# A change to a kernel

A Trainium2 kernel in Tile for eight cores. Each change is traced through the code before it is run; then its result is given, and at the end why.

## The inputs

From the reference program:

~~~python
kernel_name = 'mk_prb_d2_jaxref_r8_5742ad'
~~~

The reference program's inputs, by name, type and shape, before any split over the cores:

~~~text
L0_attn_X: bfloat16 [2, 1024, 512]
L0_attn_Wq: bfloat16 [512, 512]
L0_attn_Wk: bfloat16 [512, 128]
L0_attn_Wv: bfloat16 [512, 128]
L0_attn_Wo: bfloat16 [512, 512]
L0_ffn_W: bfloat16 [512, 512]
L0_ffn_bias: bfloat16 [512]
L0_ffn_A: bfloat16 [16, 16, 512]
L0_ffn_Bf: bfloat16 [16, 512, 16]
L0_ffn_coeffs: bfloat16 [16]
L0_ffn_scales: bfloat16 [16]
L1_attn_bv_q: bfloat16 [4, 128]
L1_attn_bv_k: bfloat16 [4, 128]
L1_attn_bv_v: bfloat16 [4, 128]
L1_ffn_router_w: bfloat16 [512, 16]
L1_ffn_router_b: bfloat16 [16]
L1_ffn_router_bias: bfloat16 [16]
L1_ffn_ew1: bfloat16 [16, 512, 128]
L1_ffn_eb1: bfloat16 [16, 128]
L1_ffn_ew2: bfloat16 [16, 512, 128]
L1_ffn_eb2: bfloat16 [16, 128]
L1_ffn_ew3: bfloat16 [16, 128, 512]
L1_ffn_eb3: bfloat16 [16, 512]
L1_ffn_sw1: bfloat16 [512, 256]
L1_ffn_sb1: bfloat16 [256]
L1_ffn_sw2: bfloat16 [512, 256]
L1_ffn_sb2: bfloat16 [256]
L1_ffn_sw3: bfloat16 [256, 512]
L1_ffn_sb3: bfloat16 [512]
~~~

## The kernel

This version passes the check below. Parts that the changes do not touch are left out, as marked.

~~~python
from contextlib import ExitStack
import ml_dtypes
import numpy as np
import concourse.bass as bass
from concourse import mybir
F32 = mybir.dt.float32
BF16 = mybir.dt.bfloat16
I32 = mybir.dt.int32
ALU = mybir.AluOpType
ACTF = mybir.ActivationFunctionType
AX = mybir.AxisListType
GROUPS = [list(range(8))]
NEG = -1.0e30
SHIFT = 300.0
def input_shard_spec():
    eight = ("core_a", "core_b", "hbm")
    return {"L0_ffn_W": (eight, None), "L0_ffn_Bf": (None, eight, None)}
def _tables():
    j = np.arange(64)
    inv = 1.0 / 10000.0 ** (np.arange(8, dtype=np.float32) / 8)
    rope = np.zeros((8, 2, 128, 32), np.float32)
    small = np.zeros((8, 2, 128, 16), np.float32)
    diag = np.zeros((8, 128, 32), np.float32)
    p = np.arange(128)
    for r in range(8):
        for g in range(2):
# ... lines 27 to 33 left out
            key = np.tile(np.arange(8), 2)
# ... lines 35 to 60 left out
def kernel(tc, ins, outs):
# ... lines 62 to 66 left out
    ET = mybir.EngineType
    with ExitStack() as ctx:
        cst = ctx.enter_context(tc.tile_pool(name="cst", bufs=1))
        wk = ctx.enter_context(tc.tile_pool(name="wk", bufs=2))
        pp = ctx.enter_context(tc.tile_pool(name="pp", bufs=5))
        psS = ctx.enter_context(tc.tile_pool(name="psS", bufs=2, space=bass.MemoryType.PSUM))
        psM = ctx.enter_context(tc.tile_pool(name="psM", bufs=2, space=bass.MemoryType.PSUM))
        psO = ctx.enter_context(tc.tile_pool(name="psO", bufs=1, space=bass.MemoryType.PSUM))
        psY = ctx.enter_context(tc.tile_pool(name="psY", bufs=1, space=bass.MemoryType.PSUM))
        ctx.enter_context(tc.manual_schedule(engines={ET.PE, ET.DVE, ET.Activation, ET.SP, ET.Pool}))
        pid = nc.sync.partition_id()
        def sb(shape, dt, name, tag=None, bufs=1):
            return cst.tile(shape, dt, name=name, tag=tag or name, bufs=bufs)
        early = tc.tile_pool(name="early", bufs=1)
        ea = early.__enter__()
        late = []
        def eb(shape, dt, name, tag=None, bufs=1):
            return ea.tile(shape, dt, name=name, tag=tag or name, bufs=bufs)
        def lb(shape, dt, name, tag=None, bufs=1):
            if not late:
                early.__exit__(None, None, None)
                late.append(ctx.enter_context(tc.tile_pool(name="late", bufs=1, reuse_waits="tile")))
            return late[0].tile(shape, dt, name=name, tag=tag or name, bufs=bufs)
        def mtile(shape, dt):
            return psM.tile(shape, dt, name="m", tag="m")
        heavy = []
        def load(out_ap, in_ap, depth=None):
            ins_ = sp.dma_start(out=out_ap, in_=in_ap)
            if depth:
                if len(heavy) >= depth:
                    tc.add_manual_dep(
                        ins_.ins, heavy[-depth].ins.name,
                        mybir.DependencyInfo(mybir.DependencyClass.Sync, mybir.DependencyReason.DATA), reason="queue depth")
                heavy.append(ins_)
            return ins_
# ... lines 102 to 109 left out
        def load_x(g):
            for b in range(2):
                sp.dma_start(
                    out=xq[g][64 * b : 64 * b + 64, :], in_=xr[bass.ds(pid, 1), b, 64 * g : 64 * g + 64, :].rearrange("o i d -> (o i) d"))
# ... lines 114 to 134 left out
        def clear_kq(g):
            dve.memset(ks[g][:], 0.0)
            dve.memset(ks[g][:, :, 16:17], 1.0)
            dve.memset(qs[g][:], 0.0)
        def clear_v(g, eng):
            eng.memset(vp[g][:], 0.0)
            eng.memset(vp[g][:, :, :, :, 16:17], 1.0)
# ... lines 142 to 145 left out
        def warm(n):
            wp = psS.tile([128, 2, 512], F32, name="S", tag="S")
            for i in range(n):
                pe.matmul(wp[:, i % 2, :], wz[:, 0:128], wz[:], start=True, stop=True, skip_group_check=True)
        def dm(n, place="Y"):
            wp = (psY if place == "Y" else psO).tile([128, 512], F32, name="dm", tag=place)
            for i in range(n):
                pe.matmul(wp[:], wz[:, 0:128], wz[:], start=True, stop=True, skip_group_check=True)
# ... lines 154 to 178 left out
        def ln_bn(x_ap, name):
            st = wk.tile([128, 6], F32, name=name + "_st")
            dve.bn_stats(out=st[:], in_=x_ap)
            return st
        def ln_rs(st, name):
            mv = wk.tile([128, 2], F32, name=name + "_mv")
            dve.bn_aggr(out=mv[:], in_=st[:])
            ve = wk.tile([128, 1], F32, name=name + "_ve")
            dve.tensor_scalar(out=ve[:], in0=mv[:, 1:2], scalar1=1e-5, scalar2=None, op0=ALU.add)
            rs = wk.tile([128, 1], F32, name=name + "_rs")
            pool.tensor_tensor(out=rs[:], in0=ve[:], in1=nhalf[:], op=ALU.pow)
            return mv, rs
        def ln_stats(x_ap, name):
            return ln_rs(ln_bn(x_ap, name), name)
        def ln_apply(x_ap, out_ap, mv, rs):
            dve.tensor_scalar(out=out_ap, in0=x_ap, scalar1=mv[:, 0:1], scalar2=rs[:], op0=ALU.subtract, op1=ALU.mult)
        def xn_transpose(g):
            tp = mtile([128, 4, 128], BF16)
            xv = xn[g][:].rearrange("p (c k) -> p k c", k=4)
            for c in range(4):
                pe.transpose(tp[:, c, :], xv[:, c, :], ident[:])
            act.copy(out=xnT[g][:], in_=tp[:])
        def do_rope(src, n, g, outs4, name, hold=None):
            cosA = rope[:, 32 * g : 32 * g + 16]
            sinA = rope[:, 32 * g + 16 : 32 * g + 32]
            t1 = ea.tile([128, n, 16], F32, name=name + "_t1", tag="rt1", bufs=2)
            t2 = ea.tile([128, n, 16], F32, name=name + "_t2", tag="rt2", bufs=2)
            s3 = src.rearrange("p (h d) -> p h d", d=16)
            dve.tensor_tensor(out=t1[:], in0=s3, in1=cosA.unsqueeze(1).to_broadcast([128, n, 16]), op=ALU.mult)
            dve.tensor_tensor(out=t2[:, :, 0:8], in0=s3[:, :, 8:16], in1=sinA[:, 0:8].unsqueeze(1).to_broadcast([128, n, 8]), op=ALU.mult)
            dve.tensor_tensor(out=t2[:, :, 8:16], in0=s3[:, :, 0:8], in1=sinA[:, 8:16].unsqueeze(1).to_broadcast([128, n, 8]), op=ALU.mult)
            if hold is not None:
                hold.append(lambda: outs4(t1, t2))
                return
            outs4(t1, t2)
        def kv_proj(g):
            kv = mtile([128, 2, 128], F32)
            for n in range(2):
                for c in range(4):
                    pe.matmul(kv[:, n, :], xnT[g][:, c, :], wkv[:, n, c, :], start=(c == 0), stop=(c == 3))
            return kv
        def k_rope(g, kv):
            def fin(t1, t2):
                dve.tensor_tensor(out=ks[g][:, :, 0:16], in0=t1[:], in1=t2[:], op=ALU.add)
            do_rope(kv[:, 0, :], 8, g, fin, "rk")
            act.copy(out=vown[g][:], in_=kv[:, 1, :])
        def k_transpose(g):
            tp = mtile([128, 2, 128], BF16)
            for h in range(2):
                pe.transpose(tp[:, h, :], ks[g][:, 4 * h : 4 * h + 4, :].rearrange("p k d -> p (k d)"), ident[:])
            act.copy(out=kown[g][:], in_=tp[:])
        def kv_gather(g):
            with tc.collective(replica_groups=GROUPS, shared_outs=[kg[g][:], vg[g][:]], sems=2) as cc:
                i1 = cc.remote_dma_broadcast_einops(
                    kg[g][:].rearrange("p r h i -> p r (h i)"), kown[g][:].rearrange("p h i -> p (h i)"),
                    remote_sem=cc.sems[0], repeat="R p f -> S p R f")
                i2 = cc.remote_dma_broadcast_einops(
                    vg[g][:], vown[g][:], remote_sem=cc.sems[1], repeat="R (k r) f -> S (R r) k f", sizes={"r": 16})
                cc.wait_inc(cc.sems[0], i1, acquire=[kg[g][:]])
                cc.wait_inc(cc.sems[1], i2, acquire=[vg[g][:]])
        def k_unpack(g, b, hs=(0, 1)):
            for h in hs:
                dve.tensor_copy(
                    out=kr[g][:, b, h].rearrange("p k r i -> p r k i"),
                    in_=kg[g][:, :, h, 64 * b : 64 * b + 64].rearrange("p r (k i) -> p r k i", k=4))
        def v_unpack(g):
            dve.tensor_copy(
                out=vp[g][:, :, :, :, 0:16].rearrange("p b k h d -> p (b k) h d"),
                in_=vg[g][:].rearrange("p k (h d) -> p k h d", d=16))
        def q_transpose(g, dst, h, eng):
            tp = mtile([128, 4, 128], BF16)
            for gg in range(4):
                pe.transpose(tp[:, gg, :], qs[g][:, h, gg, :, :].rearrange("p s d -> p (s d)"), ident[:])
            if eng is act:
                act.copy(out=dst[:, h], in_=tp[:])
            else:
                dve.tensor_copy(out=dst[:, h], in_=tp[:])
        def q_proj(g):
            qp = (psO, psY)[g].tile([128, 512], F32, name="qp", tag="OY"[g])
            for c in range(4):
                pe.matmul(qp[:], xnT[g][:, c, :], wq[:, c, :], start=(c == 0), stop=(c == 3))
            return qp
        def q_rope(g, qp, hold=None):
            def fin(t1, t2):
                for h in range(2):
                    o4 = qs[g][:, h, :, :, 0:16].rearrange("p g s d -> p s g d")
                    a4 = t1[:, 16 * h : 16 * h + 16, :].rearrange("p (s g) d -> p s g d", s=4)
                    b4 = t2[:, 16 * h : 16 * h + 16, :].rearrange("p (s g) d -> p s g d", s=4)
                    dve.tensor_tensor(out=o4, in0=a4, in1=b4, op=ALU.add)
            do_rope(qp[:], 32, g, fin, "rq", hold)
        def first_keys():
            for s in range(4):
                rows = slice(32 * s, 32 * s + 32)
                dve.tensor_copy(
                    out=kz[rows, :, s, :].rearrange("p h (b r) -> p h b r", b=2),
                    in_=kg[0][rows, :, :, :].rearrange("p r h (b i) -> p h b r i", b=2)[:, :, :, :, 0])
        def shift_scores(g):
            S = mtile([128, 8, 64], F32)
            pe.matmul(
                S[:].rearrange("p a (s k) -> p (a s) k", s=4), ident[:],
                maskb[:, 16 * g : 16 * g + 16].unsqueeze(1).to_broadcast([128, 32, 16]),
                start=True, stop=False, skip_group_check=True)
            for hg in range(8):
                pe.matmul(
                    S[:, hg, :], qT0[g][:, hg // 4, hg % 4, :], kz[:, hg // 4].rearrange("p s k -> p (s k)"),
                    start=False, stop=True, skip_group_check=True)
            return S
        def shift_write(g, h, S):
            hs = slice(4 * h, 4 * h + 4)
            dve.tensor_reduce(
                out=cmax[g][:, hs], in_=S[:, hs].rearrange("p a (s k) -> p a s k", s=4), axis=AX.X, op=ALU.max)
            dve.tensor_scalar(
                out=qs[g][:, h, :, :, 16], in0=cmax[g][:, hs], scalar1=SHIFT, scalar2=-1.0, op0=ALU.add, op1=ALU.mult)
# ... lines 292 to 308 left out
        def ffn_a():
            wps = mtile([128, 2], F32)
            for c in range(2):
                pe.matmul(wps[:, c : c + 1], er[:, c * 128 : (c + 1) * 128], cwf[:], start=True, stop=True)
            dve.tensor_copy(out=wer[:], in_=wps[:])
        def ffn_b():
            tpb = mtile([128, 2, 64], BF16)
            for c in range(2):
                pe.transpose(tpb[:, c, :], bfs[:, 8 * c : 8 * c + 8, :].rearrange("o e r -> o (e r)"), ident[0:64, 0:64])
            for c in range(2):
                dve.tensor_scalar(out=bft[:, c, :], in0=tpb[:, c, :], scalar1=wer[:, c : c + 1], scalar2=None, op0=ALU.mult)
# ... lines 320 to 338 left out
        def ffn_x(g, half):
            fp = mtile([128, 256], F32)
            cs = slice(256 * half, 256 * half + 256)
            for c in range(4):
                pe.matmul(fp[:].rearrange("p (r o) -> p r o", r=4), xnT[g][:, c, :], wfg[:, 4 * half : 4 * half + 4, c, :], start=(c == 0), stop=(c == 3))
            dve.tensor_tensor(out=xF[g][:, cs], in0=fp[:], in1=xF[g][:, cs], op=ALU.add)
# ... lines 345 to 388 left out
        D = 4
# ... lines 390 to 415 left out
        for ep in range(8):
# ... lines 417 to 426 left out
        def bind_0():
            dve.scalar_tensor_tensor(
                out=ab[:], in0=bvT[:].rearrange("p n h -> p (n h)"), scalar=-1.0, in1=bvT[:].rearrange("p n h -> p (n h)"), op0=ALU.mult, op1=ALU.max)
        def bind_a():
            ap_ = mtile([128, 12], F32)
            pe.matmul(ap_[:], onesq[:], ab[:], start=True, stop=True)
            dve.tensor_copy(out=al[:].rearrange("p n h -> p (n h)"), in_=ap_[:])
            sg = eb([128, 2, 4], F32, "sg")
            dve.tensor_scalar(out=sg[:], in0=bvT[:, 0:2, :], scalar1=0.0, scalar2=2.0, op0=ALU.is_ge, op1=ALU.mult)
            dve.tensor_scalar(out=sg[:], in0=sg[:], scalar1=-1.0, scalar2=None, op0=ALU.add)
            qk2 = eb([128, 4], F32, "qk2")
            cst_scale = float(128.0**-0.5 * 4.0 * 0.5 / (128.0 * 128.0))
            dve.tensor_tensor(out=qk[:], in0=sg[:, 0, :], in1=sg[:, 1, :], op=ALU.mult)
            dve.tensor_tensor(out=qk2[:], in0=al[:, 0, :], in1=al[:, 1, :], op=ALU.mult)
            dve.scalar_tensor_tensor(out=qk[:], in0=qk[:], scalar=cst_scale, in1=qk2[:], op0=ALU.mult, op1=ALU.mult)
        def bind_b():
            sgv = eb([128, 512], F32, "sgv")
            dve.tensor_scalar(out=sgv[:], in0=bvB[:], scalar1=0.0, scalar2=2.0, op0=ALU.is_ge, op1=ALU.mult)
            alv = eb([128, 4], F32, "alv")
            dve.tensor_scalar(out=alv[:], in0=al[:, 2, :], scalar1=0.5 / 128.0, scalar2=None, op0=ALU.mult)
            dve.scalar_tensor_tensor(
                out=vbB[:], in0=sgv[:].rearrange("p (h d) -> p h d", h=4), scalar=-1.0,
                in1=alv[:].unsqueeze(2).to_broadcast([128, 4, 128]), op0=ALU.add, op1=ALU.mult)
# ... lines 450 to 455 left out
        def q0w(G, k):
            q0 = 16 * (k - 4 * G) if k >= 4 * G else 0
            return q0, 64 - q0
        def offsets(u):
            offs = [0]
            for b, h, k in u["items"]:
                offs.append(offs[-1] + 4 * q0w(u["G"], k)[1])
            return offs
        def unit_s(u):
            G, sp2 = u["G"], u["sp2"]
            offs = offsets(u)
            S = psS.tile([128, 2, 512], F32, name="S", tag="S")
            for n, (b, h, k) in enumerate(u["items"]):
                q0, w = q0w(G, k)
                for s2 in range(2):
                    s = 2 * sp2 + s2
                    pe.matmul(
                        S[:, s2, offs[n] : offs[n + 1]].rearrange("p (g w) -> p g w", g=4),
                        kr[k // 4][32 * s : 32 * s + 32, b, h, k % 4, :, :].rearrange("p r i -> p (r i)"),
                        qT[G][32 * s : 32 * s + 32, h, :, 64 * b + q0 : 64 * b + 64],
                        start=True, stop=True, skip_group_check=True)
            tag = "P4" if u["shared"] else "P"
            P = pp.tile([128, 2, 512], BF16, name=tag, tag=tag, bufs=2 if u["shared"] else 5)
# ... lines 479 to 481 left out
            while n < len(u["items"]):
                b, h, k = u["items"][n]
                m = n + 1
                if k >= 4 * G:
                    q0, w = q0w(G, k)
                    while m < len(u["items"]) and u["items"][m][2] == k:
                        m += 1
                    v = P[:, :, offs[n] : offs[m]].rearrange("p s (g w) -> p s g w", w=w)[:, :, :, 0:16]
                    Pl[id(u)] = dve.tensor_tensor(out=v, in0=v, in1=mD.unsqueeze(1).unsqueeze(1).to_broadcast([128, 2, 4 * (m - n), 16]), op=ALU.min)
                n = m
        def pair_pv(pair, bsel, last=False):
            G = pair[0]["G"]
            offs = offsets(pair[0])
            O = Ot[(G, bsel)]
            first = True
            for n, (b, h, k) in enumerate(pair[0]["items"]):
                if b != bsel:
                    continue
                q0, w = q0w(G, k)
                for u in pair:
                    P = Pt[id(u)]
                    for s2 in range(2):
                        s = 2 * u["sp2"] + s2
                        m = pe.matmul(
                            O[32 * s : 32 * s + 32, h, :, q0:64], vp[k // 4][:, b, k % 4, 4 * h + s, :],
                            P[:, s2, offs[n] : offs[n + 1]].rearrange("p (g w) -> p g w", g=4),
                            start=(h == 0 and k == 0), stop=last, skip_group_check=True)
                        if first:
                            tc.add_manual_dep(
                                m.ins, Pl[id(pair[-1])].ins.name,
                                mybir.DependencyInfo(mybir.DependencyClass.Sync, mybir.DependencyReason.DATA), reason="four column tiles together")
                            first = False
        def o_copy(G, b):
            if G not in oT:
                oT[G] = sb([128, 2, 4, 2, 64], BF16, f"oT{G}")
            dve.tensor_copy(out=oT[G][:, :, :, b, :], in_=Ot[(G, b)][:])
        def norm_steps(G):
            hold = {}
            def a():
                tp = mtile([128, 2, 4, 128], BF16)
                for h in range(2):
                    for g in range(4):
                        pe.transpose(tp[:, h, g, :], oT[G][:, h, g].rearrange("p b i -> p (b i)"), ident[:])
                t5 = tp[:].rearrange("p h g (s d) -> p (h g) s d", s=4)
                rd = wk.tile([128, 8, 4], F32, name="rd")
                dve.reciprocal(out=rd[:], in_=t5[:, :, :, 16])
                On = wk.tile([128, 512], BF16, name="On", bufs=1)
                for h in range(2):
                    dve.tensor_tensor(
                        out=On[:, 256 * h : 256 * h + 256].rearrange("p (s g d) -> p g s d", s=4, g=4), in0=t5[:, 4 * h : 4 * h + 4, :, 0:16],
                        in1=rd[:, 4 * h : 4 * h + 4].unsqueeze(3).to_broadcast([128, 4, 4, 16]), op=ALU.mult)
                hold["On"] = On
            def t():
                onT = wk.tile([128, 4, 128], BF16, name="onT", bufs=1)
                tq = mtile([128, 4, 128], BF16)
                for c in range(4):
                    pe.transpose(tq[:, c, :], hold["On"][:, c * 128 : (c + 1) * 128], ident[:])
                dve.tensor_copy(out=onT[:], in_=tq[:])
                hold["t"] = onT
            def p(half):
                cs = slice(256 * half, 256 * half + 256)
                px = mtile([128, 256], F32)
                for c in range(4):
                    pe.matmul(px[:], hold["t"][:, c, :], wo[:, c, cs], start=(c == 0), stop=(c == 3))
                if half == 0:
                    hold["st"] = wk.tile([128, 2, 6], F32, name="ln1_st")
                dve.tensor_tensor(out=x1[G][:, cs], in0=px[:], in1=xF[G][:, cs], op=ALU.add)
                dve.bn_stats(out=hold["st"][:, half, :], in_=x1[G][:, cs])
            return dict(a=a, t=t, p0=lambda: p(0), p1=lambda: p(1), hold=hold)
        k1r, v1g, p1h = {}, {}, []
        def layer1_steps(G):
            hd = {}
            if G == 0:
                p1h.append(lb([128, 8, 2, 4, 64], BF16, "p1"))
            p1 = p1h[0]
            def ln():
                hd["st"] = ln_rs(L[G]["hold"]["st"], "ln1")
            def ap():
                xn1 = wk.tile([128, 512], BF16, name="xn1")
                ln_apply(x1[G][:], xn1[:], *hd["st"])
                hd["xn1"] = xn1
            def trp():
                x1P = lb([128, 4, 128], BF16, f"x1P_{G}")
                tp = mtile([128, 4, 128], BF16)
                xv = hd["xn1"][:].rearrange("p (c k) -> p k c", k=4)
                for c in range(4):
                    pe.transpose(tp[:, c, :], xv[:, c, :], ident[:])
                dve.tensor_copy(out=x1P[:], in_=tp[:])
                hd["x1P"] = x1P
            def tr():
                xn1 = hd["xn1"]
                x1T = lb([128, 4, 128], BF16, f"x1T_{G}")
                tp = mtile([128, 4, 128], BF16)
                for c in range(4):
                    pe.transpose(tp[:, c, :], xn1[:, c * 128 : (c + 1) * 128], ident[:])
                act.copy(out=x1T[:], in_=tp[:])
                v1 = lb([128, 512], BF16, f"v1_{G}")
                dve.tensor_tensor(out=v1[:], in0=xn1[:], in1=vbB[:].rearrange("p h d -> p (h d)"), op=ALU.mult)
                hd["v1"] = v1
                hd["x1T"] = x1T
                k1g = lb([128, 8, 4, 128], BF16, f"k1g_{G}", "kA", 1)
                v1g[G] = lb([128, 8, 512], BF16, f"v1g_{G}")
                hd["k1g"] = k1g
                v1 = hd["v1"]
                with tc.collective(replica_groups=GROUPS, shared_outs=[k1g[:], v1g[G][:]], sems=2) as cc:
                    i1 = cc.remote_dma_broadcast_einops(
                        k1g[:].rearrange("p r h i -> p r (h i)"), x1T[:].rearrange("p h i -> p (h i)"),
                        remote_sem=cc.sems[0], repeat="R p f -> S p R f")
                    i2 = cc.remote_dma_broadcast_einops(
                        v1g[G][:], v1[:], remote_sem=cc.sems[1], repeat="R (k r) f -> S (R r) k f", sizes={"r": 16})
                    cc.wait_inc(cc.sems[0], i1, acquire=[k1g[:]])
                    cc.wait_inc(cc.sems[1], i2, acquire=[v1g[G][:]])
            def q1_scale():
                q1T = lb([128, 4, 128], BF16, f"q1T_{G}")
                hd["q1T"] = q1T
                for h in range(4):
                    dve.tensor_scalar(out=q1T[:, h, :], in0=hd["x1T"][:, h, :], scalar1=qk[:, h : h + 1], scalar2=None, op0=ALU.mult)
            def unpack(h, eng):
                if h == 0:
                    k1r[G] = lb([128, 4, 2, 4, 8, 16], BF16, f"k1r_{G}")
                k1g = hd["k1g"]
                for b in range(2):
                    o = k1r[G][:, h, b].rearrange("p k r i -> p r k i")
                    i = k1g[:, :, h, 64 * b : 64 * b + 64].rearrange("p r (k i) -> p r k i", k=4)
                    if eng is act:
                        act.copy(out=o, in_=i)
                    else:
                        eng.tensor_copy(out=o, in_=i)
            def router_a():
                lg = mtile([128, 16], F32)
                for c in range(4):
                    pe.matmul(lg[:], hd["x1P"][:, c, :], rw[:, c, :], start=(c == 0), stop=False)
                pe.matmul(lg[:], ident[:], rbB[:, 0, :], start=False, stop=True)
                mx = wk.tile([128, 1], F32, name="mx")
                dve.tensor_reduce(out=mx[:], in_=lg[:], axis=AX.X, op=ALU.max, negate=True)
                ex = wk.tile([128, 16], F32, name="ex")
                sm = wk.tile([128, 1], F32, name="sm")
                act.activation(out=ex[:], in_=lg[:], func=ACTF.Exp, bias=mx[:], accum_out=sm[:])
                hd["ex"], hd["sm"] = ex, sm
            def router_b():
                rs = wk.tile([128, 1], F32, name="rsm")
                dve.reciprocal(out=rs[:], in_=hd["sm"][:])
                sc = wk.tile([128, 16], F32, name="sc")
                dve.scalar_tensor_tensor(out=sc[:], in0=hd["ex"][:], scalar=rs[:], in1=rbB[:, 1, :], op0=ALU.mult, op1=ALU.add)
                dve.tensor_reduce(out=gm[G][:, 0:4], in_=sc[:].rearrange("p (g e) -> p g e", g=4), axis=AX.X, op=ALU.max)
                g8 = wk.tile([128, 8], F32, name="g8")
                dve.max(out=g8[:], in_=gm[G][:])
                pen = wk.tile([128, 4], F32, name="pen")
                dve.tensor_scalar(out=pen[:], in0=gm[G][:, 0:4], scalar1=g8[:, 1:2], scalar2=NEG, op0=ALU.is_lt, op1=ALU.mult)
                mk = wk.tile([128, 16], F32, name="mk")
                dve.tensor_tensor(
                    out=mk[:].rearrange("p (g e) -> p g e", g=4), in0=sc[:].rearrange("p (g e) -> p g e", g=4),
                    in1=pen[:].unsqueeze(2).to_broadcast([128, 4, 4]), op=ALU.add)
                e8 = wk.tile([128, 8], F32, name="e8")
                dve.max(out=e8[:], in_=mk[:])
                sel = wk.tile([128, 16], BF16, name="sel")
                dve.tensor_scalar(out=sel[:], in0=mk[:], scalar1=e8[:, 1:2], scalar2=None, op0=ALU.is_ge)
                dve.scalar_tensor_tensor(out=gt[G][:, 0:16], in0=mk[:], scalar=e8[:, 1:2], in1=sc[:], op0=ALU.is_ge, op1=ALU.mult)
                hd["sel"] = sel
            def slots_a():
                cp = mtile([1, 16], F32)
                pe.matmul(cp[:], ones[:], hd["sel"][:], start=True, stop=True)
                key = sb([1, 16], F32, f"key{G}")
                dve.scalar_tensor_tensor(out=key[:], in0=cp[:], scalar=0.5, in1=iota[:], op0=ALU.is_gt, op1=ALU.mult)
                v8 = wk.tile([1, 8], F32, name="v8")
                dve.max(out=v8[:], in_=key[:])
                ix = sb([1, 8], mybir.dt.uint32, f"ix{G}")
                dve.max_index(out=ix[:], in_max=v8[:], in_values=key[:])
                hd["ix"], hd["key"], hd["v8"] = ix, key, v8
                hd["e"] = {}
            def slots_b():
                more = sb([1, 1], I32, f"more{G}")
                dve.tensor_scalar(out=more[:], in0=hd["v8"][0:1, 7:8], scalar1=0.5, scalar2=None, op0=ALU.is_gt)
                hd["more"] = more
            def load_slots(base):
                ix = hd["ix"] if base == 0 else hd["ix2"]
                _, vals = nc.values_load_multi_w_load_instructions(
                    ix[0:1, :], engines=[ET.PE], min_val=0, max_val=15,
                    skip_runtime_bounds_check_because="position found by max_index in a row of 16")
                hd["e"][base] = list(vals)
            def gates(base):
                es = hd["e"][base]
                gp = mtile([128, 8], F32)
                for j in range(8):
                    pe.matmul(gp[:, j : j + 1], idhalf[:], gt[G][:, bass.ds(es[j], 1)], start=(j == 0), stop=True, skip_group_check=True)
                gs = wk.tile([128, 8], F32, name="gs", tag=f"gs{base}", bufs=1)
                dve.tensor_copy(out=gs[:], in_=gp[:])
                hd[("gs", base)] = gs
            def yinit():
                tg = mtile([32, 128], BF16)
                pe.transpose(tg[:], gt[G][:], ident[:])
                gT = wk.tile([32, 128], BF16, name="gT")
                dve.tensor_copy(out=gT[:], in_=tg[:])
                hd["gT"] = gT
            def yinit2():
                yw = 512 // len(hd["Y"])
                for j, Y in enumerate(hd["Y"]):
                    pe.matmul(Y[:], hd["gT"][:], b3[:, j * yw : j * yw + yw], start=False, stop=False, skip_group_check=True)
            def moe_p(base, ep, e):
                if e == 0:
                    if G == 1 and base == 0 and ep % 2:
                        p = psS.tile([128, 2, 512], F32, name="S", tag="S")[:, 0, :].rearrange("p (n e i) -> p n e i", e=2, n=2)
                    else:
                        p = mtile([128, 2, 2, 128], F32)[:]
                    hd[("p", base, ep)] = p
                    for j in range(2):
                        if base is None:
                            pe.matmul(p[:, j], ones1[:], btile[:, 16:18, j, :], start=(j == 0), stop=False, skip_group_check=True)
                        else:
                            bt = btile[:, bass.ds(hd["e"][base][2 * ep + j], 1), :, :].rearrange("p o n i -> p (o n) i")
                            pe.matmul(p[:, :, j, :], ones1[:], bt, start=(j == 0), stop=False, skip_group_check=True)
                p = hd[("p", base, ep)]
                if base is None:
                    for c in (0, 1) if e == 0 else (2, 3):
                        pe.matmul(
                            p.rearrange("p n e i -> p n (e i)"), hd["x1P"][:, c, :], sw12[:, :, c, :], start=False, stop=(c == 3), skip_group_check=True)
                else:
                    for c in range(4):
                        rt = w12[:, bass.ds(hd["e"][base][2 * ep + e], 1), :, c, :].rearrange("p o n i -> p (o n) i")
                        pe.matmul(p[:, :, e, :], hd["x1P"][:, c, :], rt, start=False, stop=(c == 3), skip_group_check=True)
            def moe_t(base, ep):
                th = wk.tile([128, 2, 128], BF16, name="th", tag=f"moth{base or 0}", bufs=1 if base == 8 else 2)
                act.activation(out=th[:], in_=hd[("p", base, ep)][:, 0], func=ACTF.Tanh, scale=0.5)
                hd[("th", base, ep)] = th
            def moe_v(base, ep):
                p, th = hd[("p", base, ep)], hd[("th", base, ep)]
                u = wk.tile([128, 2, 128], BF16, name="u", tag=f"mou{base or 0}", bufs=1 if base == 8 else 2)
                dve.scalar_tensor_tensor(out=u[:], in0=th[:], scalar=1.0, in1=p[:, 0], op0=ALU.add, op1=ALU.mult)
                v = wk.tile([128, 2, 128], BF16, name="v", tag=f"mov{base or 0}", bufs=1 if base == 8 else 3)
                if base is None:
                    dve.tensor_tensor(out=v[:], in0=u[:], in1=p[:, 1], op=ALU.mult)
                else:
                    for e in range(2):
                        g = 2 * ep + e
                        dve.scalar_tensor_tensor(
                            out=v[:, e, :], in0=p[:, 1, e, :], scalar=hd[("gs", base)][:, g : g + 1], in1=u[:, e, :], op0=ALU.mult, op1=ALU.mult)
                hd[("v", base, ep)] = v
            def moe_h(base, ep, eng):
                tp = mtile([128, 2, 128], BF16)
                for e in range(2):
                    pe.transpose(tp[:, e, :], hd[("v", base, ep)][:, e, :], ident[:])
                hT = wk.tile([128, 2, 128], BF16, name="hT", tag=f"mohT{base or 0}", bufs=1 if base == 8 else 3)
                if eng is act:
                    act.copy(out=hT[:], in_=tp[:])
                else:
                    dve.tensor_copy(out=hT[:], in_=tp[:])
                hd[("h", base, ep)] = hT
            def moe_a(base, ep):
                moe_p(base, ep, 0)
                moe_p(base, ep, 1)
                moe_t(base, ep)
                moe_v(base, ep)
                moe_h(base, ep, dve)
            def moe_b(base, ep):
                hT = hd[("h", base, ep)]
                if base is None:
                    if G == 0:
                        hd["Y"] = [psY.tile([128, 512], F32, name="Y", tag="Y")]
                    else:
                        hd["Y"] = [psO.tile([128, 256], F32, name="Y", tag="O"), psY.tile([128, 256], F32, name="Y", tag="Y")]
                for e in range(2):
                    rt = sw3[:, e, :] if base is None else w3[:, bass.ds(hd["e"][base][2 * ep + e], 1), :].rearrange("p o i -> p (o i)")
                    yw = 512 // len(hd["Y"])
                    for j, Y in enumerate(hd["Y"]):
                        pe.matmul(Y[:], hT[:, e, :], rt[:, j * yw : j * yw + yw], start=(base is None and e == 0), stop=False, skip_group_check=True)
            def more_slots():
                rv = nc.values_load(
                    hd["more"][0:1, 0:1], engines=[ET.PE, ET.Activation, ET.DVE], min_val=0, max_val=1,
                    skip_runtime_bounds_check_because="result of a comparison")
                with tc.If(rv > 0):
                    kn = sb([1, 16], F32, f"kn{G}")
                    dve.tensor_scalar(out=kn[:], in0=hd["key"][:], scalar1=-1.0, scalar2=None, op0=ALU.mult)
                    v8b = sb([1, 8], F32, f"v8b{G}")
                    dve.max(out=v8b[:], in_=kn[:])
                    ix2 = sb([1, 8], mybir.dt.uint32, f"ix2_{G}")
                    dve.max_index(out=ix2[:], in_max=v8b[:], in_values=kn[:])
                    hd["ix2"] = ix2
                    load_slots(8)
                    gates(8)
                    for ep in range(4):
                        moe_a(8, ep)
                        moe_b(8, ep)
            items = [(b, k) for k in range(4 * G + 4) for b in range(2)]
            units1, cur, used = [], [], 0
            for b, k in items:
                w = q0w(G, k)[1]
                bank = used // 512
                if used % 512 + 4 * w > 512:
                    used = (bank + 1) * 512
                if used + 4 * w > 1024:
                    units1.append(cur)
                    cur, used = [], 0
                cur.append((b, k, used // 512, used % 512))
                used += 4 * w
            units1.append(cur)
            def at_s(u):
                S = psS.tile([128, 2, 512], F32, name="S", tag="S")
                for b, k, bank, off in u:
                    q0, w = q0w(G, k)
                    for h in range(4):
                        pe.matmul(
                            S[:, bank, off + h * w : off + (h + 1) * w], k1r[k // 4][:, h, b, k % 4, :, :].rearrange("p r i -> p (r i)"),
                            hd["q1T"][:, h, 64 * b + q0 : 64 * b + 64], start=True, stop=True, skip_group_check=True)
                T = pp.tile([128, 2, 512], BF16, name="P", tag="P")
                hd[("T", id(u))] = T
                for bank in range(2):
                    wmax = max([off + 4 * q0w(G, k)[1] for b, k, bk, off in u if bk == bank], default=0)
                    if wmax == 512 and bank == 0 and max([off + 4 * q0w(G, k)[1] for b, k, bk, off in u if bk == 1], default=0) == 512:
                        act.activation(out=T[:], in_=S[:], func=ACTF.Tanh)
                        break
                    if wmax:
                        act.activation(out=T[:, bank, 0:wmax], in_=S[:, bank, 0:wmax], func=ACTF.Tanh)
            def at_d(u):
                T = hd[("T", id(u))]
                n = 0
                while n < len(u):
                    b, k, bank, off = u[n]
                    q0, w = q0w(G, k)
                    if w == 64 and k < 4 * G:
                        m = n
                        while m < len(u) and u[m][1] < 4 * G:
                            m += 1
                        if (m - n) % 2 == 0 and b == 0:
                            dve.tensor_scalar(
                                out=p1[:, k : k + (m - n) // 2].rearrange("p k b h q -> p (k b h q)"),
                                in0=T[:].rearrange("p a q -> p (a q)")[:, 512 * bank + off : 512 * bank + off + 256 * (m - n)],
                                scalar1=1.0, scalar2=None, op0=ALU.add)
                            n = m
                            continue
                    m = n + 1
                    if m < len(u) and u[m][1] == k and u[m][2] == bank:
                        m += 1
                    src = T[:, bank, off : off + 4 * w * (m - n)].rearrange("p (h w) -> p h w", w=w)
                    dst = p1[:, k, b : b + m - n].rearrange("p b h q -> p (b h) q")
                    if k < 4 * G:
                        dve.tensor_scalar(out=dst, in0=src, scalar1=1.0, scalar2=None, op0=ALU.add)
                    else:
                        dve.scalar_tensor_tensor(
                            out=dst[:, :, q0 : q0 + 16], in0=src[:, :, 0:16], scalar=1.0,
                            in1=m01.unsqueeze(1).to_broadcast([128, 4 * (m - n), 16]), op0=ALU.add, op1=ALU.mult)
                        if w > 16:
                            dve.tensor_scalar(out=dst[:, :, q0 + 16 : 64], in0=src[:, :, 16:w], scalar1=1.0, scalar2=None, op0=ALU.add)
                    n = m
            def fin_h(half):
                cs = slice(256 * half, 256 * half + 256)
                yo = lb([128, 256], BF16, f"yoh_{half}")
                dve.tensor_tensor(out=yo[:], in0=hd["Y"][half][:], in1=x1[G][:, cs], op=ALU.add)
                hd[("yo", half)] = yo
            def fin_all():
                fgs = [lb([128, 8, 256], BF16, f"fgh_{half}") for half in range(2)]
                with tc.collective(replica_groups=GROUPS, shared_outs=[fgs[0][:], fgs[1][:]], sems=2) as cc:
                    incs = [
                        cc.remote_dma_broadcast_einops(fgs[half][:], hd[("yo", half)][:], remote_sem=cc.sems[half], repeat="R p f -> S p R f")
                        for half in range(2)]
                    for half in range(2):
                        cc.wait_inc(cc.sems[half], incs[half], acquire=[fgs[half][:]])
                for half in range(2):
                    for b, eng in enumerate((sp, act)):
                        eng.dma_start(
                            out=out[b, 512 * G : 512 * G + 512, 256 * half : 256 * half + 256].rearrange("(i r) d -> i r d", r=8),
                            in_=fgs[half][64 * b : 64 * b + 64, :, :])
            def at_pv(u, heads=range(4)):
                for h in heads:
                    for b, k, bank, off in u:
                        pe.matmul(
                            hd["Y"][h * 128 // (512 // len(hd["Y"]))][64 * b : 64 * b + 64, h * 128 % (512 // len(hd["Y"])) : h * 128 % (512 // len(hd["Y"])) + 128], p1[:, k, b, h, :],
                            v1g[k // 4][:, 4 * b + k % 4, h * 128 : (h + 1) * 128], start=False, stop=False, skip_group_check=True)
            def zero_p1():
                for kk in range(1, 4):
                    pool.memset(p1[:, kk + 4 * G, :, :, 0 : 16 * kk], 0.0)
            def fin_y():
                yo = lb([128, 512], BF16, f"yo_{G}")
                hd["yo"] = yo
                dve.tensor_tensor(out=yo[:], in0=hd["Y"][0][:], in1=x1[G][:], op=ALU.add)
            def fin_g():
                yo = hd["yo"]
                fg = lb([128, 8, 512], BF16, f"fg_{G}", "fg", 1)
                with tc.collective(replica_groups=GROUPS, shared_outs=[fg[:]], sems=1) as cc:
                    i1 = cc.remote_dma_broadcast_einops(fg[:], yo[:], remote_sem=cc.sems[0], repeat="R p f -> S p R f")
                    cc.wait_inc(cc.sems[0], i1, acquire=[fg[:]])
                for b in range(2):
                    sp.dma_start(
                        out=out[b, 512 * G : 512 * G + 512, :].rearrange("(i r) d -> i r d", r=8),
                        in_=fg[64 * b : 64 * b + 64, :, :])
            d = dict(ln=ln, ap=ap, tp=trp, tr=tr, rt=router_a, rb=router_b, zp=zero_p1, sl=slots_a, sn=slots_b, yi=yinit, y2=yinit2,
                     ld=lambda: load_slots(0), g=lambda: gates(0), sb=lambda: moe_b(None, 0),
                     q1=q1_scale, more=more_slots, fy=fin_y, fg=fin_g)
            for h in range(4):
                for nm, eng in (("A", act), ("D", dve), ("P", pool)):
                    d[f"k{h}{nm}"] = lambda h=h, eng=eng: unpack(h, eng)
            for nm, base, eps in (("s", None, (0,)), ("m", 0, range(4))):
                for ep in eps:
                    key = "S" if base is None else f"m{ep}"
                    d[key + "x"] = lambda base=base, ep=ep: moe_p(base, ep, 0)
                    d[key + "y"] = lambda base=base, ep=ep: (moe_p(base, ep, 1), moe_t(base, ep))
                    d[key + "v"] = lambda base=base, ep=ep: moe_v(base, ep)
                    d[key + "h"] = lambda base=base, ep=ep: moe_h(base, ep, dve if G == 0 and ep == 0 else act)
                    if base is not None:
                        d[key + "b"] = lambda ep=ep: moe_b(0, ep)
            for i, u in enumerate(units1):
                d[f"s{i}"] = lambda u=u: at_s(u)
                d[f"d{i}"] = lambda u=u: at_d(u)
                d[f"v{i}"] = lambda u=u: at_pv(u)
                d[f"v{i}l"] = lambda u=u: at_pv(u, (0, 1))
                d[f"v{i}r"] = lambda u=u: at_pv(u, (2, 3))
            d["f0"] = lambda: fin_h(0)
            d["f1"] = lambda: fin_h(1)
            d["fa"] = fin_all
            d["n"] = len(units1)
            return d
        def unit(G, sp2, items, shared=False):
            return dict(G=G, sp2=sp2, items=items, shared=shared)
        plan = []
        for G in range(2):
            packs = [(0, 1, 3)] if G == 0 else [(0, 1), (2, 3), (4, 5, 7)]
            us = {b: [[unit(G, sp2, [(b, h, k) for k in pk]) for sp2 in range(2)] for h in range(2) for pk in packs] for b in range(2)}
            sh = [unit(G, sp2, [(b, h, 2 if G == 0 else 6) for b in range(2) for h in range(2)], True) for sp2 in range(2)]
            seq = [(pr, 0, None) for pr in us[0]] + [(sh, 0, "o0")] + [(pr, 1, None) for pr in us[1]]
            seq[-1] = (seq[-1][0], 1, sh)
            plan += seq
        L = {}
        def steps(G, names):
            for nm in names.split():
                if nm == "p0" and G == 0:
                    L[0].update(layer1_steps(0))
                    dve.tensor_scalar(out=sw3[:], in0=sw3[:], scalar1=0.5, scalar2=None, op0=ALU.mult)
                L[G][nm]()
        def open_layer(G):
            L[G] = dict(norm_steps(G), **layer1_steps(G))
        sh1 = []
        sh1 = []
        sh1 = []
        lo = [
            lambda: (dm(1, "O"), q_transpose(1, qT0[1], 0, dve), ffn_a()),
            lambda: (q_transpose(1, qT0[1], 1, dve), dm(1)),
            lambda: sh1.append(shift_scores(1)),
            lambda: (shift_write(1, 0, sh1[0]), shift_write(1, 1, sh1[0]), dm(2)),
            lambda: (ffn_b(), dm(2)),
            lambda: (q_transpose(1, qT[1], 0, act), dm(1)),
            lambda: (q_transpose(1, qT[1], 1, dve), ffn_c(0)),
            lambda: (ffn_c(1), k_unpack(1, 0), dm(1)),
            lambda: (dm(2), k_unpack(1, 1)),
            lambda: (dm(1), v_unpack(1), bind_0()),
        ]
        hi = ["bind dm1", "a", "X00", "t dm1", "X01", "p0", "p1 ln", "X10", "X11 ap dm1", "dm2", "tp dm1", "tr dm1", "rt zp dm1", "Sx", "Sy", "rb dm2", "Sv dm2", "sl Sh dm2", "sn yi ld dm2", "g sb",
              "m0x", "m0y y2", "m0v q1 m1x", "m0h", "m1y m0b k0P k1P k2P k3P", "m1v"]
        def slot(n):
            if n < len(lo):
                if lo[n]:
                    lo[n]()
                return
            n -= len(lo)
            if n == 0:
                ab_now()
            if n < len(hi):
                steps(0, hi[n])
        def ab_now():
            L[0] = dict(norm_steps(0))
            for g in range(2):
                for half in range(2):
                    L[0][f"X{g}{half}"] = lambda g=g, half=half: ffn_x(g, half)
            L[0]["bind0"] = bind_0
            L[0]["bind"] = lambda: (bind_a(), bind_b())
            L[0]["dm1"] = lambda: dm(1)
            L[0]["dm2"] = lambda: dm(2)
        def pv_of(entry):
            pair, b, extra = entry
            G = pair[0]["G"]
            if (G, b) not in Ot:
                Ot[(G, b)] = psO.tile([128, 2, 4, 64], F32, name="O", tag="O")
            pair_pv(pair, b, last=extra is not None)
            if extra == "o0":
                o_copy(G, 0)
            elif extra is not None:
                pair_pv(extra, 1, last=True)
                o_copy(G, 1)
        k = 0
        for n in range(len(plan) + 1):
            if n == 1:
                dm(4, "O")
            if n < len(plan):
                unit_s(plan[n][0][0])
            if n:
                slot(k)
                k += 1
            if n < len(plan):
                unit_s(plan[n][0][1])
            if n:
                pv_of(plan[n - 1])
                slot(k)
                k += 1
        open_layer(1)
        while k < len(lo) + len(hi):
            slot(k)
            k += 1
        steps(0, "m2x")
        steps(1, "a")
        steps(0, "m1h m2y m1b")
        steps(1, "t")
        steps(0, "m3x m2v")
        steps(1, "p0 p1")
        steps(0, "m3y m2h s0")
        steps(1, "ln")
        steps(0, "m2b s1")
        dm(1, "O")
        steps(1, "ap")
        steps(0, "d1")
        steps(1, "tp tr rt zp rb Sx Sy")
        steps(0, "m3v m3h d0 m3b v0 v1")
        steps(1, "sl sn ld")
        steps(1, "Sv Sh g")
        steps(0, "more fy")
        steps(1, "sb more k0P k1P k2P k3P")
        steps(0, "fg")
        steps(1, "m0x m0y yi m0v q1 m1x m1y m0h s0 m1v m2x m2y m0b m1h d0 s1 y2 m2v d1 m1b m3x m3y m2h s2 m3v d2 m2b m3h s3 v0 d3 m3b v1 v2l v3l f0 v2r v3r f1 fa")
~~~

## The check

Each version is built for the chip and then run in the instruction-level simulator with its race detector on. The run must end, and the outputs must be finite and agree with the reference within bounds. A version can fail by a data race, a semaphore race, a deadlock, NaN or inf, wrong values, a read of memory that it has not written, or a refusal by the build. The simulator fills memory that was never written with NaN and refuses most reads of bytes that still belong to an earlier tile. Tile gives a tile its slot at its first write; tiles of one tag take their slots in the order in which the code first writes them, while other ready work may be reordered; a deadlock over slots is found when the kernel is built.

## Change 1, to the kernel above

~~~diff
--- before.py
+++ after.py
@@ -679,7 +679,7 @@
                     pe.matmul(Y[:], hd["gT"][:], b3[:, j * yw : j * yw + yw], start=False, stop=False, skip_group_check=True)
             def moe_p(base, ep, e):
                 if e == 0:
-                    if G == 1 and base == 0 and ep % 2:
+                    if G == 1 and (base is None or (base == 0 and ep % 2)):
                         p = psS.tile([128, 2, 512], F32, name="S", tag="S")[:, 0, :].rearrange("p (n e i) -> p n e i", e=2, n=2)
                     else:
                         p = mtile([128, 2, 2, 128], F32)[:]
@@ -923,8 +923,8 @@
             lambda: (dm(2), k_unpack(1, 1)),
             lambda: (dm(1), v_unpack(1), bind_0()),
         ]
-        hi = ["bind dm1", "a", "X00", "t dm1", "X01", "p0", "p1 ln", "X10", "X11 ap dm1", "dm2", "tp dm1", "tr dm1", "rt zp dm1", "Sx", "Sy", "rb dm2", "Sv dm2", "sl Sh dm2", "sn yi ld dm2", "g sb",
-              "m0x", "m0y y2", "m0v q1 m1x", "m0h", "m1y m0b k0P k1P k2P k3P", "m1v"]
+        hi = ["bind dm1", "a", "X00", "t dm1", "X01", "p0", "p1 ln", "X10", "X11 ap dm1", "dm2", "tp dm1", "tr dm1", "rt zp dm1", "Sx", "Sy", "rb dm2", "Sv dm2", "sl Sh dm2", "sn yi ld dm2", "g sb m0x",
+              "m0y y2", "m0v m1x", "m1y m0h q1", "m1v m0b m2x", "m2y m1h k0P k1P k2P k3P", "m1b"]
         def slot(n):
             if n < len(lo):
                 if lo[n]:
@@ -974,23 +974,27 @@
         while k < len(lo) + len(hi):
             slot(k)
             k += 1
-        steps(0, "m2x")
+        dm(1, "O")
+        steps(0, "m2v")
         steps(1, "a")
-        steps(0, "m1h m2y m1b")
+        steps(0, "m3x")
         steps(1, "t")
-        steps(0, "m3x m2v")
+        steps(0, "m3y m2h")
         steps(1, "p0 p1")
-        steps(0, "m3y m2h s0")
+        steps(0, "s0 m2b s1 m3v m3h")
         steps(1, "ln")
-        steps(0, "m2b s1")
-        dm(1, "O")
+        steps(0, "m3b")
+        dm(2, "O")
         steps(1, "ap")
         steps(0, "d1")
-        steps(1, "tp tr rt zp rb Sx Sy")
-        steps(0, "m3v m3h d0 m3b v0 v1")
-        steps(1, "sl sn ld")
-        steps(1, "Sv Sh g")
-        steps(0, "more fy")
-        steps(1, "sb more k0P k1P k2P k3P")
+        steps(1, "tp tr rt")
+        steps(0, "d0")
+        steps(1, "zp rb Sx Sy")
+        steps(0, "v0 v1 more")
+        steps(1, "sl sn")
+        dm(1, "O")
+        steps(1, "Sv ld g")
+        steps(0, "fy")
+        steps(1, "k0P k1P k2P k3P")
         steps(0, "fg")
-        steps(1, "m0x m0y yi m0v q1 m1x m1y m0h s0 m1v m2x m2y m0b m1h d0 s1 y2 m2v d1 m1b m3x m3y m2h s2 m3v d2 m2b m3h s3 v0 d3 m3b v1 v2l v3l f0 v2r v3r f1 fa")
+        steps(1, "m0x m0y Sh yi sb m0v q1 s0 m1x m1y m0h more d0 s1 m1v m2x m2y m0b m1h d1 s2 y2 m2v d2 m1b m3x m3y m2h s3 m3v m2b v0 m3h d3 v1 m3b v2l v3l f0 v2r v3r f1 fa")
~~~

### Trace

1. The hunks, in order.
 - `moe_p`: for `G == 1`, `base is None` now takes a `psS` tile (tag "S", 2 buffers of two banks) instead of an `mtile` (tag "m", 2 buffers of one bank).
 - `hi`: the last seven entries are regrouped. `m0x` moves up to the `g sb` entry, and `m2x`, `m2y`, `m1h`, `m1b` of layer 0 come into the list.
 - Tail: layer-0 steps m2v to m3b come earlier. There are new `dm(..., "O")` calls on `psO`. `more` of layer 0 goes between `Sy` and `Sv` of G=1.
 - Last line: `Sh` and `sb` of G=1 follow `m0y`, and `more` of G=1 follows `m0h`.

2. Count of slots. `plan` has 5 entries for G=0 (2+1+2) and 13 for G=1 (6+1+6), so 18. The loop calls `slot` twice for n = 1..18, so 36 times. `lo` has 10 entries. `hi` had 20 + 6 = 26 and again has 20 + 6. The positions of everything up to `sn yi ld dm2` are unchanged.

3. Is each step still run once? Layer 0 in `hi`: m0x m0y y2 m0v m1x m1y m0h q1 m1v m0b m2x m2y m1h k0P..k3P m1b. The tail adds m2v, m3x, m3y, m2h, s0, m2b, s1, m3v, m3h, m3b, d1, d0, v0, v1, more, fy, fg. Nothing is missing or doubled. G=1 has a, t, p0, p1, ln, ap, tp, tr, rt, zp, rb, Sx, Sy, sl, sn, Sv, ld, g, four k steps, and then the last line, which holds Sh, yi, sb, y2, q1, more, m0..m3 with x, y, v, h, b, s0..s3, d0..d3, v0, v1, v2l, v3l, v2r, v3r, f0, f1, fa. Units for G=1: (k0,k1), (k2,k3), (k4,k5,k6 b0), (k6 b1,k7), so four, which matches.

4. Is the new operand legal? `psS.tile([128, 2, 512])[:, 0, :]` is 512 fp32, one bank, viewed as n=2, e=2, i=128. `p[:, j]` is [128,2,128]. `p.rearrange("p n e i -> p n (e i)")` merges adjacent dims of an AP, giving [128,2,256], 512 columns. The first matmul has `start=(j == 0)`, which clears the bits of that bank only. By the PSUM page of the Trainium skill, the second half's first write then finds clear bits and overwrites. Bank 1 of the tile is neither written nor read. `moe_t` and `moe_v` read `p[:, 0]` and `p[:, 1]`, both written. Each DVE instruction has one PSUM input and one from SBUF (`th` or `u`). Legal.

5. Slots of tag "S" around `Sx`. s0 and s1 of layer 0 take two, each freed by the Tanh in `at_s`, earlier in the code. `Sx` takes one until `Sv`. The next allocations are s0 and m1x of G=1, both after `Sv`. m1x is then held until `m1v`; s1 comes between and takes the slot freed by s0's Tanh. s2 comes after `m1v`. m3x holds a slot until `m3v`, and s3 in between uses the one freed by s2's Tanh. No allocation waits for a later instruction.

6. Slots of tag "m", layer 0. p0 (m0x) is read by the Tanh and m0v, before m1x. p1 (m1x) holds one slot; `m0h` takes the other. m1v frees p1 before m2x. p2 holds one; `m1h` the other. m2v stands before `a` of G=1, so p2 is free for that transpose tile.

7. Does p3 starve the tail? Allocations: m3x (p3), t (tq), m2h, p0, p1, then m3v frees p3 and m3h allocates. Strict rotation would make m2h wait for p3, whose reader `m3v` is later. But tile slots come from a free pool. The former order shows that too: it held p3 from `m3x` through p0, p1, m2h, tp, tr and rt before `m3v`. Here tq, m2h's tile, px0 and px1 follow each other in the other slot, each freed by a copy or add earlier in the code. This closes without a cycle.

8. Tag "m", G=1 end. p0 (m0x) holds one slot through `Sh` and `yi`. `Sh`'s tile is freed by `act.copy`, then `yi` takes that slot, freed by the `gT` copy. m0v frees p0. m0h's tile is freed by `act.copy`. p2 (m2x) is held while m1h uses the other, and m2v precedes m2h. Closed.

9. The If blocks need "m" slots for `gates(8)`, four `p` and four transposes. At `more` of layer 0 there is no live "m" tile, because `Sx` lives in `psS`; m3h, lg and the earlier tiles are consumed. At `more` of G=1, m1's `p` is in `psS` and m0h's tile has been read. Inside, `p` is freed by `moe_v` before `moe_h` allocates. SBUF tags end in 8 (`moth8`, `mou8`, `mov8`, `mohT8`, `gs8`), so `moth0` and `mohT0` tiles held across the block are not reused. Matmul groups of Sx and m1x ended before the block. Closed.

10. Is `Y` initialised before every accumulation? G=0: `g sb m0x` allocates and starts Y, and `y2` and `m0b` follow. The last `dm2` on "Y" is the preceding entry, so no warm-up tile is asked for in `psY` while it is live. G=0's Y gets v0, v1 and `more` before `fy`, which stands before `sb` of G=1 takes `psY`. G=1: `sb` starts both half tiles before `m0b`, `more`, `y2` and v0. The new `dm(..., "O")` calls all come after `o_copy(1, 1)` and before `sb` of G=1. `f0` follows m3b and v3l; later matmuls v2r and v3r go to the other bank. Closed.

11. SBUF slots with moved lifetimes. `gs0` has one buffer: m3v of layer 0 reads it before `g` of G=1. `moth0` has two: Sv precedes m0y, m0v precedes m1y, and m1v precedes m2y. `mov0` and `mohT0` have three: S's `v` goes at `Sh`, its `hT` at `sb`, before m0h. "P" has five: the at most two or three open T tiles fit. `kA`: tr of G=1 comes after layer 0's unpacks, as before. Late tiles keep their order: yo_0, k1r_1, fg, q1T_1.

12. Producers. q1 of layer 0 precedes s0, and the four unpacks precede it. `hd["e"][0]` is set by `ld` before `g` and m0x in both layers. `ld` of G=1 now follows layer 0's `more`, so PE holds fewer loaded values there; at G=1's `more` two sets of eight are live, as before. p1: d0 of G=1 overwrites k 0..1 after v0 and v1 of layer 0; `zp` writes k 5..7, which layer 0 does not read. Collectives keep the order tr, fg, fa on every core, and none stands inside an If.

13. The lines left out of `unit_s` and `ffn_c` are not touched by the moved steps. The riskiest new access is the `psS` tile of `Sx`, held over layer 0's `more` until `Sv`. It is closed because no "S" tile is asked for between them and the block draws only on "m". All slot waits point backwards in the code, and every accumulation has its start. The forecast is a pass.

Verdict before the run: it passes the check (chance of passing: 85 in 100).

### Result

The version passed the check.

## Why change 1 passed

A near version deadlocked:

~~~text
concourse.bass_interp.DeadlockException: Deadlock detected!
Tile m_1684 (needed by I-1660, BassTileConditionalBlock from kernel.py::751) is waiting for a slot of tag 'm' (without tag= or offset=, a tile's tag is its name) of pool 'psM' (bufs=2); only 1 of that tag's slots is held (by m_1614), but this control-flow block can't start until as many are free as its body uses.
If the tiles on a line above must be live at the same time, raise bufs= for their tag or give some of them another tag.
Core 0, ins I-1796, InstMatmult from kernel.py::643 deadlocked waiting for instruction I-1660, BassTileConditionalBlock from kernel.py::751 to start in instruction I-1796
[cut]
~~~

From that version to this one:

~~~diff
--- before.py
+++ after.py
@@ -680,5 +680,5 @@
             def moe_p(base, ep, e):
                 if e == 0:
-                    if G == 1 and base == 0 and ep % 2:
+                    if G == 1 and (base is None or (base == 0 and ep % 2)):
                         p = psS.tile([128, 2, 512], F32, name="S", tag="S")[:, 0, :].rearrange("p (n e i) -> p n e i", e=2, n=2)
                     else:
~~~

The easiest place to break is layer 0's `more`, which now stands between `Sy` and `Sv` of G=1. At that point the shared expert's result tile, written by `Sx` and `Sy`, is still waiting for its reader `moe_v` in `Sv`. Inside the If, `gates(8)`, `moe_p(8, …)` and `moe_h(8, …)` all take `mtile` slots.

The message states the rule: the block "can't start until as many are free as its body uses". In the near version the condition `G == 1 and base == 0 and ep % 2` was false for `base is None`, so the `Sx` tile took tag 'm'. It must be the printed holder `m_1614`, since it is the only tile live at this block that the differing line takes off 'm', and with it gone the block starts: one of the two slots was held, and the block I-1660 was unable to start. Its release needs `Sv`, which the code places after the block; I-1796, an `InstMatmult`, by its line number the count matmul of `slots_a`, also waits for the block.

The line `(base is None or (base == 0 and ep % 2))` puts that tile in `psS`, on tag "S". The block takes no "S" tile, since `base` is 8 there, and no "S" tile is first written between `Sx` and `Sv`. Both 'm' slots can therefore become free before the block. In the kernel before the change, `Sx` did use 'm', but `Sv Sh g` stood before layer 0's `more`, which protected it.

On a chip. No chip run of this version is shown, and a pass in the simulator leaves that open.

The trace in hindsight. The forecast was right. Steps 9 and 13 decided it: "there is no live "m" tile, because `Sx` lives in `psS`", with the held tile named as the riskiest access. The recount agrees: 18 plan entries, 36 slot calls, 10 and 26 list entries, four G=1 units. Step 9 weighs the slots the body uses but leaves unsaid that the whole block waits until they are free; the message supplies that rule. Step 7 infers the free pool from the former order as well as stating it. The pass settles the doubts over p3 in step 7, the slots in step 8 and whether the two If blocks get their slots; it does not show that either body was taken. Step 13 sets `unit_s` and `ffn_c` aside as unseen and untouched by the moved steps.

To carry over. When a Tile conditional block is moved between the write and the last read of a PSUM tile, count the slots of each tag its body uses and check that none needed is held by a tile whose reader comes after the block; moving the tile to a tag that the block does not use is what kept this case alive.
